# A change to a kernel

A Trainium2 kernel in raw Bass. Each change is traced through the code before it is run; then its result is given, and at the end why.

## The inputs

The reference program's inputs, by name, type and shape:

~~~text
x: float32 [1, 128, 256]
ctx_1024: float32 [1, 12544, 256]
fside_Bx16xSxS2_0: float32 [1, 16, 128, 12544]
mask_BxS2_bf1: bool [1, 12544]
L0_xattn_W_q: float32 [256, 256]
L0_xattn_W_k: float32 [256, 256]
L0_xattn_W_v: float32 [256, 256]
L0_attn_source_embedding: float32 [512, 256]
L0_attn_value_embedding: float32 [512, 256]
L0_attn_Wq: float32 [256, 1024]
L0_attn_bq: float32 [1024]
L0_attn_Wk: float32 [256, 1024]
L0_attn_bk: float32 [1024]
L0_attn_Wv: float32 [256, 1024]
L0_attn_bv: float32 [1024]
L0_attn_Wo: float32 [1024, 256]
L0_attn_bo: float32 [256]
L0_attn_ln_g: float32 [256]
L0_attn_ln_b: float32 [256]
L0_ffn_Wr: float32 [256, 8]
L0_ffn_Wg: float32 [8, 256, 512]
L0_ffn_Wu: float32 [8, 256, 512]
L0_ffn_Wd: float32 [8, 512, 256]
L0_ffn_Sg: float32 [256, 512]
L0_ffn_Su: float32 [256, 512]
L0_ffn_Sd: float32 [512, 256]
L1_xattn_Wq: float32 [256, 256]
L1_xattn_bq: float32 [256]
L1_xattn_Wk: float32 [256, 256]
L1_xattn_bk: float32 [256]
L1_xattn_Wv: float32 [256, 256]
L1_xattn_bv: float32 [256]
L1_xattn_Wo: float32 [256, 256]
L1_xattn_bo: float32 [256]
L1_attn_Win: float32 [256, 256]
L1_attn_bin_: float32 [256]
L1_attn_A_log: float32 [256, 64]
L1_attn_B: float32 [256, 64]
L1_attn_C: float32 [256, 64]
L1_attn_Dp: float32 [256]
L1_attn_dt: float32 [256]
L1_attn_Wout: float32 [256, 256]
L1_attn_bout: float32 [256]
L1_ffn_Wg: float32 [256, 8]
L1_ffn_bg: float32 [8]
L1_ffn_We: float32 [8, 256, 256]
L1_ffn_be: float32 [8, 256]
L2_xattn_Wq: float32 [256, 1024]
L2_xattn_Wk: float32 [256, 1024]
L2_xattn_Wv: float32 [256, 1024]
L2_xattn_Wo: float32 [1024, 256]
L2_attn_Wq: float32 [256, 16, 64]
L2_attn_Wkv_down: float32 [256, 64]
L2_attn_Wk_up: float32 [64, 16, 64]
L2_attn_Wv_up: float32 [64, 16, 64]
L2_attn_Wout: float32 [16, 64, 256]
L2_ffn_router_w: float32 [256, 16]
L2_ffn_router_b: float32 [16]
L2_ffn_w1: float32 [16, 256, 512]
L2_ffn_b1: float32 [16, 512]
L2_ffn_w2: float32 [16, 512, 256]
L2_ffn_b2: float32 [16, 256]
L3_xattn_Wq: float32 [256, 256]
L3_xattn_bq: float32 [256]
L3_xattn_Wk: float32 [256, 256]
L3_xattn_bk: float32 [256]
L3_xattn_Wv: float32 [256, 256]
L3_xattn_bv: float32 [256]
L3_xattn_Wo: float32 [256, 256]
L3_xattn_bo: float32 [256]
L3_attn_Wq: float32 [256, 256]
L3_attn_bq: float32 [256]
L3_attn_Wk: float32 [256, 256]
L3_attn_bk: float32 [256]
L3_attn_Wv: float32 [256, 256]
L3_attn_bv: float32 [256]
L3_attn_Wo: float32 [256, 256]
L3_attn_bo: float32 [256]
L3_ffn_Ws1: float32 [256, 1024]
L3_ffn_bs1: float32 [1024]
L3_ffn_Ws2: float32 [512, 256]
L3_ffn_bs2: float32 [256]
L3_ffn_We1: float32 [12, 256, 1536]
L3_ffn_be1: float32 [12, 1536]
L3_ffn_We2: float32 [12, 768, 256]
L3_ffn_be2: float32 [12, 256]
L3_ffn_Wr: float32 [256, 12]
L3_ffn_br: float32 [12]
~~~

## The kernel

This version passes the check below. Parts that the changes do not touch are left out, as marked.

~~~python
from contextlib import ExitStack, contextmanager
import numpy as np
import concourse.bass as bass
from concourse import mybir
F32 = mybir.dt.float32
BF16 = mybir.dt.bfloat16
U8 = mybir.dt.uint8
I32 = mybir.dt.int32
ALU = mybir.AluOpType
ACT = mybir.ActivationFunctionType
AX = mybir.AxisListType.X
P = 128
D = 256
KT = D // P
SK = 12544
HEADS = 16
CH = SK // P
# ... lines 18 to 33 left out
    def sb(self, name, shape, dt=F32):
        return self.ctx.enter_context(self.nc.sbuf_tensor(f"{self.name}_{name}", list(shape), dt))
# ... lines 36 to 44 left out
        ph = Phase(nc, ctx, name)
# ... lines 46 to 51 left out
def token_norm(nc, ph, com, xnT_ps, busy=18):
    stats, mv, rstd = ph.sb("stats", [P, 6]), ph.sb("mv", [P, 2]), ph.sb("rstd", [P, 1])
    norm_step, root_ready, xn_ready, xnT_in_psum, xnT_ready = (
        ph.sem(s) for s in ("norm_step", "root_ready", "xn_ready", "xnT_in_psum", "xnT_ready"))
# ... lines 56 to 80 left out
TURNS = 4
# ... lines 82 to 86 left out
        self.com, self.at = com, at
# ... lines 88 to 238 left out
        self.nc, self.com, self.a = nc, com, a
# ... lines 240 to 242 left out
        S = ph.sem
# ... lines 244 to 295 left out
def prepare_context(nc, com, a, scr):
    with phase(nc, "prep") as ph:
# ... lines 298 to 314 left out
        turn = ph.ps("turn", [P, TURNS, 512])
# ... lines 316 to 318 left out
        S = ph.sem
# ... lines 320 to 322 left out
        ctx_loaded, turn_in_psum, ctxT_stored = (
# ... lines 324 to 328 left out
        hi_ready, rest_ready, mid_ready, parts_ready = (
            S(s) for s in ("hi_ready", "rest_ready", "mid_ready", "parts_ready"))
        parts_stored = [S(f"parts_stored{i}") for i in range(2)]
        narrow_stored, held = S("narrow_values_stored"), S("held")
# ... lines 333 to 650 left out
def common(nc, ctx):
    class Shared:
        pass
    com, scr = Shared(), Shared()
    def sb(name, shape, dt=F32):
        return ctx.enter_context(nc.sbuf_tensor("all_" + name, shape, dt))
    com.x, com.xn, com.xnT = sb("x", [P, D]), sb("xn", [P, D]), sb("xnT", [P, KT, P])
    com.ident, com.identb = sb("ident", [P, P]), sb("identb", [P, P], BF16)
    com.S, com.mx0 = sb("S", [P, SK]), sb("mx0", [P, GRP])
    com.k_rev = sb("k_rev", [P, KT, P])
    scr.ctxT = nc.dram_tensor("scratch_ctxT", [P, KT, SK], F32).ap()
# ... lines 662 to 669 left out
def head_stream(nc, ph, com, heads, vw, att, v_src, q=None, k_half=None, k_loads=None, bias=None, ring=R, lag=LAG,
# ... lines 671 to 677 left out
    scores_ps = [ph.ps(f"scores{i}", [P, 512]) for i in range(2)] if q is not None or ctxT is not None else None
    out_ps = ph.ps("out", [P, 512])
    tiles = P // vw // 2 if vw < 64 else P // vw if vw < P else 1
    if tiles > 1:
        out_parts, select = ph.sb("out_parts", [P, P]), ph.sb("select", [P, vw])
        parts_ready, summed, cleared = ph.sem("parts_ready"), ph.sem("summed"), ph.sem("cleared")
# ... lines 684 to 686 left out
    S = ph.sem
    scores_full, scores_taken, negmax_ready, max_step = (
        S("scores_full"), S("scores_taken"), S("negmax_ready"), S("max_step"))
    exp_done, turned, weighed, rowsum_taken, out_step, out_taken = (
        S(s) for s in ("exp_done", "turned", "weighed", "rowsum_taken", "out_step", "out_taken"))
# ... lines 692 to 694 left out
    held, held_by_vector = S("held"), S("held_by_vector")
# ... lines 696 to 703 left out
    run.exp_done, run.out_taken, run.scores_full, run.negmax = exp_done, out_taken, scores_full, negmax
# ... lines 705 to 725 left out
    def load_head(sp, k, v, first=False):
# ... lines 727 to 738 left out
    def on_sync(sp):
        sp.sem_inc(scores_taken, 2)
        sp.sem_inc(weighed, ring)
        sp.sem_inc(rowsum_taken, 1)
        sp.sem_inc(out_taken, 1)
# ... lines 744 to 752 left out
    def scores(pe, h, c):
        if k_loads is not None and c % (GRP // 2) == 0:
            j = c // (GRP // 2)
            pe.wait_ge(k_loaded[j], (h + 1) * 16 * n_k)
        for b in (2 * c, 2 * c + 1):
            pe.wait_ge(scores_taken, h * 2 * GRP + b + 1)
            if ctxT is None:
                j, at = b // GRP, b % GRP
                nc.tensor.matmul(scores_ps[b % 2][:, 0:HB], q[:, bass.ds(h * P, P)],
                                 k_half[j][:, at * HB:(at + 1) * HB], start=True, stop=True).then_inc(scores_full, 1)
            else:
                for k in range(KT):
                    last = nc.tensor.matmul(scores_ps[b % 2][:, 0:HB], q_cur[:, k, :],
                                            ctxT[:, k, b * HB:(b + 1) * HB], start=(k == 0), stop=(k == KT - 1))
                last.then_inc(scores_full, 1)
    def turn(pe, h, c):
# ... lines 769 to 775 left out
    def weigh(pe, h, c):
# ... lines 777 to 780 left out
        if c == 0:
            pe.wait_ge(out_taken, h + 1)
# ... lines 783 to 793 left out
        last.then_inc(weighed, 1)
    def sum_tiles(pe, h):
        pe.wait_ge(parts_ready, h + 1)
        nc.tensor.matmul(sum_ps[:, 0:vw], out_parts[:, :], select[:, :], start=True, stop=True).then_inc(summed, 1)
    def tensor_head(pe, h, following):
        for c in range(GRP + lag):
            if c < GRP:
                turn(pe, h, c)
                if following:
                    scores(pe, h + 1, c)
            if c >= lag:
                weigh(pe, h, c - lag)
        if tiles > 1:
            sum_tiles(pe, h)
    def on_tensor(pe, before_scores=lambda pe, h: None):
        if tiles > 1:
            pe.wait_ge(cleared, 1)
        if more_scores:
            before_scores(pe, 0)
            for c in range(GRP):
                if ctx_loaded is not None and c % 2 == 0:
                    pe.wait_ge(ctx_loaded[c // 2], 16)
# ... lines 816 to 821 left out
    def copy_turned(eng, copy, h, c):
        eng.wait_ge(turned, h * GRP + c + 1)
        eng.wait_ge(weighed, h * GRP + c + 1)
# ... lines 825 to 840 left out
    def max_of(dve, h, rowmax_ap=None):
# ... lines 842 to 844 left out
        nc.vector.reduce_max(negmax[:, :], rowmax_ap, AX).then_inc(max_step, 1)
        dve.wait_ge(max_step, h + 1)
        nc.vector.tensor_scalar(negmax[:, :], negmax[:, :], -1.0, None, ALU.mult).then_inc(negmax_ready, 1)
    def leave(dve, h):
        dve.wait_ge(exp_done, h * GRP + GRP)
        nc.vector.reduce_sum(total[:, :], rowsum[:, :], AX).then_inc(rowsum_taken, 1)
# ... lines 851 to 853 left out
        dve.wait_ge(weighed, h * GRP + GRP + ring)
        product = out_ps
        if tiles > 1:
            product = sum_ps
            nc.vector.tensor_copy(out_parts[:, :], out_ps[:, 0:P]).then_inc(parts_ready, 1)
            dve.wait_ge(summed, h + 1)
        nc.vector.tensor_scalar(att[:, bass.ds(h * vw, vw)], product[:, 0:vw], inverse[:, 0:1], None,
                                ALU.mult).then_inc(out_taken, 1)
    def vector_head(dve, h, following):
        for c in range(GRP):
            if by[c] == "v":
                copy_turned(dve, nc.vector.tensor_copy, h, c)
            if following:
                take_scores(dve, h + 1, c)
        if following:
            max_of(dve, h + 1)
        leave(dve, h)
    def on_vector(dve):
        if tiles > 1:
            nc.vector.memset(out_ps[:, 0:P], 0.0)
            nc.vector.reduce_sum(select[:, :], com.ident[:, :].rearrange("p (a e) -> p e a", a=tiles)[:, 0:vw, :],
                                 AX).then_inc(cleared, 1)
# ... lines 876 to 885 left out
        dve.wait_ge(out_taken, heads + 1)
# ... lines 887 to 897 left out
    def on_scalar(act):
        if heads > 1:
            turn = 4
# ... lines 901 to 907 left out
def head_stream_turned(nc, ph, com, att, keys, q, sum_ps):
# ... lines 909 to 915 left out
    out_parts, select = ph.sb("out_parts", [P, P]), ph.sb("select", [P, VW])
    turned_ps = [ph.ps(f"turned{i}", [P, 1024]) for i in range(2)]
    scores_ps = [ph.ps(f"scores{i}", [P, 512]) for i in range(2)]
    out_ps = ph.ps("out", [P, 512])
    nmT_ps = sum_ps[:, 256:512].bitcast(BF16)
    S = ph.sem
    scores_full, scores_taken, nm_step, nm_ready, nmT_in_psum, q_ready = (
        S(s) for s in ("scores_full", "scores_taken", "nm_step", "nm_ready", "nmT_in_psum", "max_in_q"))
    turned_full, exp_done, weighed, parts_ready, summed, out_step, out_taken, cleared, held = (
        S(s) for s in ("turned_full", "exp_done", "weighed", "parts_ready", "summed", "out_step", "out_taken",
                       "cleared", "held"))
# ... lines 927 to 935 left out
    def on_sync(sp):
        sp.sem_inc(scores_taken, 2)
        sp.sem_inc(exp_done, 2)
        sp.sem_inc(weighed, ring)
        sp.sem_inc(parts_ready, 1)
# ... lines 941 to 953 left out
    def scores(pe, h, s, b):
        j, at = b // GRP, b % GRP
        if at == 0:
            pe.wait_ge(k_loaded[s][j], (h // 2 + 1 if isinstance(h, int) else h[0] + 1) * 16 * N_K)
        hh = h if isinstance(h, int) else h[0] * 2 + h[1]
        pe.wait_ge(scores_taken, hh * NB + b + 1)
        nc.tensor.matmul(scores_ps[b % 2][:, 0:HB], q[:, bass.ds(hh * P, P)],
                         kt[s][j][:, at * HB:(at + 1) * HB], start=True, stop=True).then_inc(scores_full, 1)
# ... lines 962 to 969 left out
    def weigh(pe, h, c):
        if c % (GRP // 2) == 0:
            pe.wait_ge(v_loaded[c // (GRP // 2)], h * 16 + 16)
        if c == 0:
            pe.wait_ge(parts_ready, h + 1)
        pe.wait_ge(exp_done, h * GRP + c + 1 + 2)
        for i in range(GC):
            k = c * GC + i
            at = k % tiles * (P // tiles)
            last = nc.tensor.matmul(out_ps[at:at + VW, 0:P], v_half[k // (CH // 2)][:, k % (CH // 2), :],
                                    pT[c % ring][:, i * P:(i + 1) * P], start=(k < tiles), stop=(k >= CH - tiles))
        last.then_inc(weighed, 1)
    def sum_tiles(pe, h):
        pe.wait_ge(parts_ready, h + 2)
        nc.tensor.matmul(sum_ps[:, 0:VW], out_parts[:, :], select[:, :], start=True, stop=True).then_inc(summed, 1)
# ... lines 985 to 1023 left out
    def take_scores(dve, h, b):
        dve.wait_ge(scores_full, h * NB + b + 1)
        nc.vector.reduce_max(rowmax[:, b:b + 1], scores_ps[b % 2][:, 0:HB], AX).then_inc(scores_taken, 1)
    def maxima(dve, h):
        n = 6
        dve.wait_ge(scores_taken, (h + 1) * NB + 2)
        nc.vector.reduce_max(nm[:, :], rowmax[:, :], AX).then_inc(nm_step, 1)
# ... lines 1031 to 1041 left out
    def leave_bank(dve, h):
        dve.wait_ge(weighed, h * GRP + GRP + ring)
        nc.vector.tensor_copy(out_parts[:, :], out_ps[:, 0:P]).then_inc(parts_ready, 1)
    def divide(dve, h):
        dve.wait_ge(summed, h + 1)
        nc.vector.reciprocal(inverse[:, :], sum_ps[:, VW - 1:VW]).then_inc(out_step, 1)
        dve.wait_ge(out_step, h + 1)
        nc.vector.tensor_scalar(att[:, bass.ds(h * 16, 16)], sum_ps[:, 0:16], inverse[:, 0:1], None,
                                ALU.mult).then_inc(out_taken, 1)
    def vector_head(dve, h, following, after, first):
        for c in range(GRP):
            if following:
                for b in range(first_bank[c], first_bank[c] + per_slot[c]):
                    take_scores(dve, h + 1, b)
            if c == 3 and not first:
                divide(dve, h - 1)
        if following:
            maxima(dve, h + 1)
            place_maxima(dve, h + 1)
        if after:
            for b in range(EARLY):
                take_scores(dve, h + 2, b)
        leave_bank(dve, h)
    def on_vector(dve):
        nc.vector.memset(out_ps[:, 0:P], 0.0)
        nc.vector.reduce_sum(select[:, :], com.ident[:, :].rearrange("p (a e) -> p e a", a=tiles)[:, 0:VW, :],
                             AX).then_inc(cleared, 1)
# ... lines 1069 to 1080 left out
        dve.wait_ge(out_taken, HEADS)
    def on_scalar(act):
        turn = 4
        with act.Fori(0, HEADS // turn) as g:
            for c in range(turn * GRP):
                act.wait_ge(turned_full, g * turn * GRP + c + 1)
                act.wait_ge(weighed, g * turn * GRP + c + 1)
# ... lines 1088 to 1091 left out
def l0_cross_attention(nc, com, a, scr, load_next):
    with phase(nc, "l0x") as ph:
        att = ph.sb("att", [P, D])
        attT = ph.sb("attT", [P, KT, P])
# ... lines 1096 to 1099 left out
        last_ps = ph.ps("last", [P, 512])
        wv_loaded, attT_in_psum, attT_ready, y_in_psum, x_ready = (
            ph.sem(s) for s in ("wv_loaded", "attT_in_psum", "attT_ready", "y_in_psum", "x_ready"))
        with nc.Block() as block:
# ... lines 1104 to 1109 left out
            def _(pe):
                run.on_tensor(pe)
                pe.wait_ge(run.out_taken, 2)
                for k in range(KT):
                    last = nc.tensor.transpose(last_ps[:, k * P:(k + 1) * P], att[:, k * P:(k + 1) * P], com.ident[:, :])
                last.then_inc(attT_in_psum, 1)
                pe.wait_ge(attT_ready, 1)
# ... lines 1117 to 1120 left out
                last.then_inc(y_in_psum, 1)
            @block.vector
            def _(dve):
                run.on_vector(dve)
                dve.wait_ge(attT_in_psum, 1)
                nc.vector.tensor_copy(attT[:, :, :].rearrange("p k n -> p (k n)"), last_ps[:, 0:D]).then_inc(attT_ready, 1)
                dve.wait_ge(y_in_psum, 1)
# ... lines 1128 to 1132 left out
def cross_attention_16(nc, com, a, scr, layer, begun, load_next, keys=None):
# ... lines 1134 to 1139 left out
    with phase(nc, n + "x") as ph:
        att = ph.sb("att", [P, D])
        attT = ph.sb("attT", [P, KT, P])
# ... lines 1143 to 1153 left out
        last_ps = ph.ps("last", [P, 512])
# ... lines 1155 to 1169 left out
        att_stored, att_read, att_ready, attT_in_psum, attT_ready, y_in_psum, x_step = (
            ph.sem(s) for s in ("att_stored", "att_read", "att_ready", "attT_in_psum", "attT_ready", "y_in_psum", "x_step"))
        rows_set = ph.sem("rows_set")
        with nc.Block() as block:
            @block.sync
            def _(sp):
# ... lines 1176 to 1179 left out
                if not masked:
                    sp.wait_ge(att_ready, 1)
                    sp.dma_start(scr.att1.rearrange("h t e -> t h e"),
                                 att[:, :].rearrange("t (h e) -> t h e", e=16)).then_inc(att_stored, 16)
                    sp.wait_ge(att_stored, 16)
                    sp.dma_start(att[:, :], scr.att1.rearrange("h (a b) e -> (h a) (b e)", b=16)).then_inc(att_read, 16)
            @block.tensor
            def _(pe):
# ... lines 1188 to 1218 left out
                last.then_inc(attT_in_psum, 1)
                pe.wait_ge(attT_ready, 1)
# ... lines 1221 to 1223 left out
                last.then_inc(y_in_psum, 1)
            @block.vector
            def _(dve):
# ... lines 1227 to 1251 left out
                nc.vector.tensor_tensor(att[:, :], att[:, :], bb["bv"][:, :], ALU.add).then_inc(att_ready, 1)
                dve.wait_ge(attT_in_psum, 1)
                nc.vector.tensor_copy(attT[:, :, :].rearrange("p k n -> p (k n)"), last_ps[:, 0:D]).then_inc(attT_ready, 1)
                nc.vector.tensor_tensor(com.x[:, :], com.x[:, :], bb["bo"][:, :], ALU.add).then_inc(x_step, 1)
                dve.wait_ge(x_step, 1)
                dve.wait_ge(y_in_psum, 1)
# ... lines 1258 to 1273 left out
def l2_cross_attention(nc, com, a, scr, ahead, spare, load_next):
    VW = 64
    W = HEADS * VW
    UNITS = 14
    SLOTS = 4
    def blocks_of(u):
        return 8 if u % 2 == 0 else 6
    def first_of(u):
        return u // 2 * 14 + u % 2 * 8
    def half_of(u):
        return blocks_of(u) // 2 * P
    with phase(nc, "l2x") as ph:
        S = ph.sem
        att = ph.sb("att", [P, W])
        ctx_loaded = ahead.loaded
        wk = ahead.wk
        q_all = ph.sb("q_all", [P, HEADS * P])
        keys = [spare[0][:, 0:512], ph.sb("keys", [P, 512])]
        out_parts = spare[1][:, 0:P]
        select = spare[1][:, P:P + VW]
# ... lines 1294 to 1299 stand in the diff
        ones, inverse = ph.sb("ones", [P, P]), ph.sb("inverse", [P, 1])
        scores_ps = [ph.ps(f"scores{i}", [P, 1024]) for i in range(2)]
        keys_ps = [ph.ps(f"key_bank{i}", [P, 512]) for i in range(2)]
        out_bank, misc = ph.ps("out", [P, 512]), ph.ps("misc", [P, 512])
        out_ps = out_bank[:, 0:P]
        top_ps, minus_ps, sum_ps, total_ps = (misc[:, n:n + w] for n, w in ((0, P), (P, P), (2 * P, VW), (3 * P, 1)))
        at = [0]
        def scratch(*shape):
            n = int(np.prod(shape))
            v = com.S[:, at[0]:at[0] + n]
            at[0] += n
            return v.rearrange("p (a b) -> p a b", a=shape[0])
        wq = scratch(KT, W)
        at[0] = 0
        wo, attT = scratch(8, D), scratch(8, P)
        def in_memory(u):
            n = first_of(u) * P
            return com.S[:, n:n + blocks_of(u) * P]
# ... lines 1318 to 1324 stand in the diff
        q_cur_ready, wk_cur_ready, keys_full, keys_copied = (
            S(s) for s in ("q_cur_ready", "wk_cur_ready", "keys_full", "keys_copied"))
        scores_full, maxed, stored, shifted, exp_done, weighed, added = (
# ... lines 1328 to 1335 stand in the diff
            @block.sync
            def _(sp):
                def load_values(h, odd, u, first=False):
                    j = (odd * UNITS + u) % SLOTS
                    if not first:
                        hold(sp, held, weighed, h * UNITS + u + 1 - SLOTS)
                    sp.dma_start(values[j][:, 0:blocks_of(u), :],
                                 scr.v["v2"][bass.ds(h, 1), :, first_of(u):first_of(u) + blocks_of(u), :]
                                 .rearrange("a p c e -> (a p) c e")).then_inc(v_loaded[j], 16)
                for odd in range(2):
                    for u in range(UNITS):
                        load_values(odd, odd, u, first=odd == 0 and u < SLOTS)
                with sp.Fori(1, HEADS // 2) as i:
# ... lines 1349 to 1357 stand in the diff
                def take_weights(h, odd):
                    nc.gpsimd.tensor_copy(wk_cur[odd][:, :, :], wk[:, :, bass.ds(h * VW, VW)]).then_inc(wk_cur_ready, 1)
                def take_query(h, odd):
                    nc.gpsimd.tensor_copy(q_cur[odd][:, :], q_all[:, bass.ds(h * P, P)]).then_inc(q_cur_ready, 1)
                def add(h, odd, u):
                    n = blocks_of(u) * P
                    hold(pool, held_by_pool, exp_done, h * UNITS + u + 1)
                    if u == 0:
                        nc.gpsimd.tensor_copy(sums[odd][:, 0:n], in_memory(u)).then_inc(added, 1)
                    else:
                        pool.wait_ge(added, h * UNITS + u)
                        nc.gpsimd.tensor_tensor(sums[odd][:, 0:n], sums[odd][:, 0:n], in_memory(u),
                                                ALU.add).then_inc(added, 1)
                def pool_head(h, odd, more=True, first=False):
                    if more:
                        pool.wait_ge(keys_full, (h + 1) * UNITS)
                        take_weights(h + 2, odd)
                        pool.wait_ge(scores_full, (h + 1) * UNITS)
                        take_query(h + 2, odd)
                    if not first:
                        pool.wait_ge(blocks_summed, h - 1)
                    for u in range(UNITS):
                        add(h, odd, u)
                nc.gpsimd.memset(ones[:, :], 1.0).then_inc(ones_set, 1)
                pool.wait_ge(wk_loaded, 16)
                for h in range(2):
                    take_weights(h, h)
                pool.wait_ge(q_ready, 2)
                for h in range(2):
                    take_query(h, h)
                for h in range(2):
                    pool_head(h, h, first=True)
# ... lines 1390 to 1397 stand in the diff
                    if u == 0:
                        pe.wait_ge(wk_cur_ready, h + 1)
                    if not (first and u < 2):
                        pe.wait_ge(keys_copied, h * UNITS + u - 1)
                    n = half_of(u)
                    for k in range(KT):
                        for half in range(2):
                            c = u % 2 * 1024 + half * n
                            last = nc.tensor.matmul(keys_ps[u % 2][half * VW:(half + 1) * VW, 0:n], wk_cur[odd][:, k, :],
                                                    ahead.piece[u // 2][:, k, c:c + n],
                                                    start=(k == 0), stop=(k == KT - 1))
                    last.then_inc(keys_full, 1)
                def scores(h, odd, u, first=False):
                    if u == 0:
                        pe.wait_ge(q_cur_ready, h + 1)
                    pe.wait_ge(keys_copied, h * UNITS + u + 1)
                    if not (first and u < 2):
                        pe.wait_ge(stored, h * UNITS + u - 1)
                    for i in range(blocks_of(u) // 2):
                        for half in range(2):
                            rows = slice(half * VW, (half + 1) * VW)
                            c = half * 512 + i * P
                            last = nc.tensor.matmul(scores_ps[u % 2][:, c:c + P], keys[u % 2][rows, i * P:(i + 1) * P],
                                                    q_cur[odd][rows, :], start=True, stop=True)
                    last.then_inc(scores_full, 1)
                def weigh(pair, odd, u):
                    h = pair * 2 + odd
                    m = odd * UNITS + u
                    pe.wait_ge(v_loaded[m % SLOTS], (pair * (2 * UNITS // SLOTS) + m // SLOTS + 1) * 16)
                    if u == 0 and not (isinstance(h, int) and h == 0):
                        pe.wait_ge(parts_ready, h)
                    pe.wait_ge(exp_done, h * UNITS + u + 1)
                    for i in range(blocks_of(u)):
                        k = first_of(u) + i
                        row = k % 2 * VW
                        last = nc.tensor.matmul(out_ps[row:row + VW, :], values[m % SLOTS][:, i, :],
                                                com.S[:, k * P:(k + 1) * P], start=(k < 2), stop=(k >= CH - 2))
                    last.then_inc(weighed, 1)
                def turn_top(h):
                    pe.wait_ge(top_ready, h + 1)
                    pe.wait_ge(out_taken, h)
                    nc.tensor.transpose(top_ps, top[:, :], com.ident[:, :]).then_inc(top_turned, 1)
                def spread_largest(h):
                    pe.wait_ge(diagonal_ready, h + 1)
                    nc.tensor.matmul(minus_ps, ones[:, :], diagonal[:, :], start=True, stop=True).then_inc(minus_full, 1)
                def sum_parts(h):
                    pe.wait_ge(parts_ready, h + 1)
# ... lines 1445 to 1454 stand in the diff
                        if u < 2 and not (first or second):
# ... lines 1456 to 1473 stand in the diff
                    for k in range(KT):
                        for half in range(2):
                            last = nc.tensor.matmul(scores_ps[h // 8][half * VW:(half + 1) * VW, h % 8 * P:(h % 8 + 1) * P],
                                                    wq[:, k, h * VW:(h + 1) * VW], com.xnT[:, k, :],
                                                    start=(k == 0), stop=(k == KT - 1))
                    if h % 8 == 7:
                        last.then_inc(q_in_psum, 1)
# ... lines 1481 to 1521 stand in the diff
                    dve.wait_ge(largest_ready, h + 1)
                    nc.vector.tensor_scalar(diagonal[:, :], com.ident[:, :], largest[:, 0:1], -1.0,
                                            ALU.mult, ALU.mult).then_inc(diagonal_ready, 1)
                def shift(h, u):
                    if u == 0:
                        dve.wait_ge(minus_ready, h + 1)
                    dve.wait_ge(stored, h * UNITS + u + 1)
                    part = in_memory(u).rearrange("p (b t) -> p b t", t=P)
                    nc.vector.tensor_tensor(part, part, minus[:, :].unsqueeze(1).to_broadcast([P, blocks_of(u), P]),
                                            ALU.add).then_inc(shifted, 1)
                def leave_parts(h):
                    dve.wait_ge(weighed, (h + 1) * UNITS)
                    nc.vector.tensor_copy(out_parts[:, :], out_ps).then_inc(parts_ready, 1)
                def sum_of(h, odd):
                    dve.wait_ge(added, (h + 1) * UNITS)
                    nc.vector.reduce_sum(sum_of_blocks[:, :], sums[odd][:, :].rearrange("p (b t) -> p t b", t=P),
                                         AX).then_inc(blocks_summed, 1)
                def divide(h):
                    dve.wait_ge(summed, h + 1)
                    nc.vector.reciprocal(inverse[:, :], total_ps).then_inc(inverse_ready, 1)
                    dve.wait_ge(inverse_ready, h + 1)
                    nc.vector.tensor_scalar(att[:, bass.ds(h * VW, VW)], sum_ps, inverse[:, 0:1], None,
                                            ALU.mult).then_inc(out_taken, 1)
                def vector_head(h, odd, first=False, second=False, last=False):
                    if not first:
                        take_largest(h - 1)
                    for u in range(UNITS):
                        if not last:
                            take_max(h, u)
                        if not first:
                            if u == 0:
                                shift(h - 1, 0)
                                if not second:
                                    leave_parts(h - 2)
                                shift(h - 1, 1)
                                if not second:
                                    sum_of(h - 2, odd)
                            elif u + 1 < UNITS:
# ... lines 1560 to 1567 stand in the diff
                                     AX).then_inc(cleared, 1)
                for i in range(2):
                    dve.wait_ge(q_in_psum, i + 1)
                    nc.vector.tensor_scalar(q_all[:, i * 1024:(i + 1) * 1024], scores_ps[i][:, :], 0.125, None,
                                            ALU.mult).then_inc(q_ready, 1)
                nc.vector.sem_inc(out_taken, 1)
                vector_head(0, 0, first=True)
                vector_head(1, 1, second=True)
# ... lines 1576 to 1587 stand in the diff
            @block.scalar
            def _(act):
                def copy_keys(h, u, first=False):
                    act.wait_ge(keys_full, h * UNITS + u + 1)
                    if not (first and u < 2):
                        act.wait_ge(scores_full, h * UNITS + u - 1)
                    n = half_of(u)
                    nc.scalar.copy(keys[u % 2][:, 0:n], keys_ps[u % 2][:, 0:n]).then_inc(keys_copied, 1)
                def store_scores(h, u, first=False):
                    act.wait_ge(maxed, h * UNITS + u + 1)
                    if not first:
                        act.wait_ge(weighed, (h - 1) * UNITS + u + 1)
                        act.wait_ge(added, (h - 1) * UNITS + u + 1)
                    nc.scalar.copy(in_memory(u).rearrange("p (a n) -> p a n", a=2),
                                   by_halves(scores_ps[u % 2][:, :], u)).then_inc(stored, 1)
# ... lines 1603 to 1610 left out
                def scalar_head(h, first=False, second=False, last=False, before_last=False):
                    for u in range(UNITS):
                        if u == 0:
                            if not (first or second):
                                exponential(h - 2, UNITS - 1)
                            if not first:
                                store_scores(h - 1, UNITS - 2, first=second)
# ... lines 1618 to 1646 left out
def gate_steps(nc, ph, com, E, top, eps=0.0, tau=None):
# ... lines 1648 to 1690 left out
    def __init__(self, nc, ph, com, at, name, E, router, ups, down, router_bias=None, up_bias=None, down_bias=None, shared=None):
# ... lines 1692 to 1743 left out
def experts(nc, com, a, name, begun, top, hid, act_func, act_at, lin_at=None, U=1, T=4, eps=0.0, tau=None,
# ... lines 1745 to 1751 left out
    with phase(nc, name) as ph:
        S = ph.sem
# ... lines 1754 to 1761 left out
        out_ps = [ph.ps(f"out{i}", [P, 512]) for i in range(2)]
        misc_ps = ph.ps("misc", [P, 512])
# ... lines 1764 to 1779 left out
        small_loaded, held = begun.small_loaded, S("held")
# ... lines 1781 to 1789 left out
        with nc.Block() as block:
# ... lines 1791 to 1832 left out
            def _(pe):
# ... lines 1834 to 1863 left out
                if down_bias is not None:
                    pe.wait_ge(gates_ready, 1)
                    nc.tensor.transpose(misc_ps[0:E, 0:P], gates[:, :], com.ident[:, :]).then_inc(gatesT_in_psum, 1)
# ... lines 1867 to 1913 left out
            def accumulate(dve, m, o, last_unit, gate):
# ... lines 1915 to 1917 left out
                if gate is None:
                    nc.vector.tensor_tensor(acc[:, :], out_ps[o][:, 0:D], acc[:, :], ALU.add).then_inc(acc_done, 1)
# ... lines 1920 to 1923 left out
            def _(dve):
# ... lines 1925 to 1932 left out
                if up_bias is not None:
# ... lines 1934 to 1936 left out
                    nc.vector.tensor_copy(biasT[:, :], out_ps[0][:, 0:n_rows]).then_inc(bias_ready, 1)
# ... lines 1938 to 1942 left out
                with dve.Fori(0, E // EU) as g:
                    def weighed(j):
# ... lines 1945 to 1977 left out
def l1_experts(nc, com, a, begun, load_next):
    E, OT = a["L1_ffn_We"].shape[0], a["L1_ffn_We"].shape[1] // P
    with phase(nc, "l1f") as ph:
        S = ph.sem
# ... lines 1982 to 1986 left out
        misc_ps = ph.ps("misc", [P, 512])
# ... lines 1988 to 1994 left out
        with nc.Block() as block:
# ... lines 1996 to 1999 left out
            def _(pe):
# ... lines 2001 to 2027 left out
                nc.tensor.transpose(misc_ps[0:E, 0:P], gates[:, :], com.ident[:, :]).then_inc(gatesT_in_psum, 1)
# ... lines 2029 to 2055 left out
class FewKeys:
    def __init__(self, nc, ph, com, keys, width, qm, kT, v, mask):
        self.nc, self.ph, self.com, self.keys, self.width = nc, ph, com, keys, width
# ... lines 2059 to 2063 left out
        S = ph.sem
# ... lines 2065 to 2070 left out
        self.attT = ph.sb("attT", [P, HEADS * width // P, P])
        if not self.wide:
            self.att = ph.sb("att", [P, HEADS * width])
# ... lines 2074 to 2077 left out
    def on_tensor(self, pe):
        nc = self.nc
        def scores(r):
            if r >= 2:
                pe.wait_ge(self.masked, r - 1)
            for j in range(self.per):
                h = r * self.per + j
                last = nc.tensor.matmul(self.s_ps[r % 2][:, j * self.keys:(j + 1) * self.keys], self.qm[:, h, :],
                                        self.kT[:, h // self.tile_heads, :], start=True, stop=True)
            last.then_inc(self.scores_full, 1)
        def turn(r):
# ... lines 2089 to 2095 left out
        def weigh(r):
# ... lines 2097 to 2125 left out
        pe.wait_ge(self.attT_ready, 2 if self.wide else 1)
    def on_vector(self, dve):
        nc, per, keys = self.nc, self.per, self.keys
        steps = 0
        def maximum(r):
# ... lines 2131 to 2137 left out
            nc.vector.reduce_max(self.big[:, cols], self.e[r][:, :].rearrange("p (h s) -> p h s", h=per),
                                 AX).then_inc(self.max_step, 1)
            dve.wait_ge(self.max_step, 2 * r + 1)
            nc.vector.tensor_scalar(self.big[:, cols], self.big[:, cols], -1.0, None, ALU.mult).then_inc(self.max_step, 1)
        def normalise(r):
            cols = slice(r * per, (r + 1) * per)
            dve.wait_ge(self.exp_done, r + 1)
            nc.vector.reciprocal(self.total[:, cols], self.total[:, cols]).then_inc(self.inverse_ready, 1)
            dve.wait_ge(self.inverse_ready, r + 1)
# ... lines 2147 to 2196 left out
        S = ph.sem
# ... lines 2198 to 2271 left out
def l2_attention(nc, com, a, begun, load_next):
    W, LD = 64, a["L2_attn_Wkv_down"].shape[1]
    AW = HEADS * W
    NT = AW // P
    with phase(nc, "l2a") as ph:
        S = ph.sem
        wq, wd, wk, wv, loaded = begun.wq, begun.wd, begun.wk, begun.wv, begun.loaded
        wo = ph.sb("wo", [P, NT, D])
# ... lines 2280 to 2287 left out
        wo_loaded, rows_made, mask_made, latent_full, latT_ready, q_full, k_full, v_full = (
# ... lines 2289 to 2368 left out
        S = ph.sem
# ... lines 2370 to 2473 left out
def l0_attention(nc, com, a, begun, load_next):
    W = 64
    VW = W + 1
    AW = HEADS * W
    NT, ST = AW // P, a["L0_attn_source_embedding"].shape[0] // P
    TILES = ST + 1
    Q = ST
    with phase(nc, "l0a") as ph:
        S = ph.sem
# ... lines 2483 to 2485 left out
        wo = ph.sb("wo", [P, NT, D])
# ... lines 2487 to 2494 left out
        over, att = ph.sb("over", [P, NT, 2, 1]), ph.sb("att", [P, AW])
        probs = [feature[:, i, :] for i in range(4)]
        attT = feature[:, 4, :].rearrange("p (t n) -> p t n", n=P)
        pair = [ph.ps(f"pair{i}", [P, 1024]) for i in range(4)]
# ... lines 2499 to 2501 left out
        scores_ps = pair[0:2]
        out_ps, y_ps = [halves[2][0], halves[3][0]], halves[3][1]
# ... lines 2504 to 2515 left out
        ones_set, scores_full, exp_done, out_full, over_ready, out_taken, att_turned, attT_ready = (
            S(s) for s in ("ones_set", "scores_full", "exp_done", "out_full", "over_ready", "out_taken", "att_turned",
                           "attT_ready"))
        with nc.Block() as block:
# ... lines 2520 to 2529 left out
            def _(pe):
# ... lines 2531 to 2575 left out
                def scores(r):
                    if r >= 2:
                        pe.wait_ge(exp_done, r - 1)
                    for s in range(ST):
                        last = nc.tensor.matmul(scores_ps[r % 2][:, s * 2 * P:(s + 1) * 2 * P], kT[:, r, s * P:(s + 1) * P],
                                                qm[:, 2 * r:2 * r + 2, :].rearrange("p h n -> p (h n)"),
                                                start=True, stop=True)
                    last.then_inc(scores_full, 1)
                def weigh(r):
                    pe.wait_ge(exp_done, r + 1)
                    if r >= 2:
                        pe.wait_ge(out_taken, r - 1)
                    for j in range(2):
                        h = 2 * r + j
                        for s in range(ST):
                            last = nc.tensor.matmul(out_ps[r % 2][:, j * VW:(j + 1) * VW],
                                                    probs[r % 4][:, (2 * s + j) * P:(2 * s + j + 1) * P],
                                                    v[:, s, h * VW:(h + 1) * VW], start=(s == 0), stop=(s == ST - 1))
                    last.then_inc(out_full, 1)
# ... lines 2595 to 2642 left out
            def _(dve):
                def shift(i):
                    m = "q" if i == Q else "k"
                    dve.wait_ge(w_loaded[m], 32)
                    for half in range(2):
                        c = slice(half * 512, (half + 1) * 512)
                        dve.wait_ge(product_full, 2 * i + half + 1)
                        nc.vector.tensor_tensor(feature[:, i, c], product_ps[i % 2][half][:, :], bias[m][:, c],
                                                ALU.add).then_inc(z_ready, 1)
                    dve.wait_ge(z_ready, 2 * (i + 1))
                    if i >= 2:
                        dve.wait_ge(squares_summed, i - 1)
                    nc.vector.tensor_scalar(low[i % 2][:, :], feature[:, i, :], 0.0, None, ALU.min).then_inc(low_ready, 1)
# ... lines 2656 to 2747 left out
        com, scr = common(nc, ctx)
# ... lines 2749 to 2815 left out
~~~

## The check

Each version is built for the chip and then run in the instruction-level simulator with its race detector on. The run must end, and the outputs must be finite and agree with the reference within bounds. A version can fail by a data race, a semaphore race, a deadlock, NaN or inf, wrong values, a read of memory that it has not written, or a refusal by the build. The simulator fills memory that was never written with NaN and refuses most reads of bytes that still belong to an earlier tile.

## Change 1, to the kernel above

~~~diff
--- before.py
+++ after.py
@@ -1294,6 +1294,7 @@
         wk_cur = [spare[1][:, n:n + P].rearrange("p (k e) -> p k e", k=KT) for n in (2 * P, 3 * P)]
         q_cur = [ph.sb(f"q_cur{i}", [P, P]) for i in range(2)]
         values = [ph.sb(f"values{j}", [P, 8, VW]) for j in range(SLOTS)]
+        top_of_first, top_of_last = (ph.sb(f"top_of_{n}", [P, P]) for n in ("first", "last"))
         tops, top = ph.sb("tops", [P, 1024]), ph.sb("top", [P, P])
         sums, sum_of_blocks = [ph.sb(f"sums{i}", [P, 1024]) for i in range(2)], ph.sb("sum_of_blocks", [P, P])
         largest, diagonal, minus = ph.sb("largest", [P, 1]), ph.sb("diagonal", [P, P]), ph.sb("minus", [P, P])
@@ -1318,7 +1319,7 @@
         def by_halves(ap, u):
             return ap.rearrange("p (a n) -> p a n", a=2)[:, :, 0:half_of(u)]
         norm_vector, norm_scalar, norm_tensor = token_norm(
-            nc, ph, com, keys_ps[0][:, 0:D].rearrange("p (k n) -> p k n", k=KT))
+            nc, ph, com, misc[:, 0:D].rearrange("p (k n) -> p k n", k=KT), busy=0)
         wq_loaded, wk_loaded = ahead.wq_loaded, ahead.wk_loaded
         q_in_psum, q_ready, cleared, ones_set = S("q_in_psum"), S("q_ready"), S("cleared"), S("ones_set")
         v_loaded = [S(f"v_loaded{j}") for j in range(SLOTS)]
@@ -1328,8 +1329,8 @@
             S(s) for s in ("scores_full", "maxed", "stored", "shifted", "exp_done", "weighed", "added"))
         top_ready, top_turned, largest_ready, diagonal_ready, minus_full, minus_ready = (
             S(s) for s in ("top_ready", "top_turned", "largest_ready", "diagonal_ready", "minus_full", "minus_ready"))
-        parts_ready, blocks_summed, summed, inverse_ready, out_taken, held, held_by_pool = (
-            S(s) for s in ("parts_ready", "blocks_summed", "summed", "inverse_ready", "out_taken", "held", "held_by_pool"))
+        parts_ready, blocks_summed, summed, inverse_ready, out_taken, held, held_by_pool, folded = (
+            S(s) for s in ("parts_ready", "blocks_summed", "summed", "inverse_ready", "out_taken", "held", "held_by_pool", "folded"))
         wo_loaded, attT_in_psum, attT_ready, y_in_psum, x_ready = (
             S(s) for s in ("wo_loaded", "attT_in_psum", "attT_ready", "y_in_psum", "x_ready"))
         with nc.Block() as block:
@@ -1349,9 +1350,9 @@
                     for odd in range(2):
                         for u in range(UNITS):
                             load_values(i * 2 + odd, odd, u)
-                sp.wait_ge(weighed, HEADS * UNITS - 4)
+                sp.wait_ge(added, HEADS * UNITS - 10)
+                sp.dma_start(wo, a["L2_xattn_Wo"].rearrange("(k p) n -> p k n", p=P)).then_inc(wo_loaded, 16)
                 sp.wait_ge(added, HEADS * UNITS - 4)
-                sp.dma_start(wo, a["L2_xattn_Wo"].rearrange("(k p) n -> p k n", p=P)).then_inc(wo_loaded, 16)
                 load_next(sp)
             @block.gpsimd
             def _(pool):
@@ -1390,8 +1391,7 @@
                 with pool.Fori(1, HEADS // 2 - 1) as i:
                     for odd in range(2):
                         pool_head(i * 2 + odd, odd)
-                for odd in range(2):
-                    pool_head(HEADS - 2 + odd, odd, more=False)
+                pool_head(HEADS - 2, 0, more=False)
             @block.tensor
             def _(pe):
                 def key_product(h, odd, u, first=False):
@@ -1445,10 +1445,39 @@
                     nc.tensor.matmul(sum_ps, out_parts[:, :], select[:, :], start=True, stop=True)
                     pe.wait_ge(blocks_summed, h + 1)
                     nc.tensor.matmul(total_ps, sum_of_blocks[:, :], ones[:, 0:1], start=True, stop=True).then_inc(summed, 1)
+                def weigh_last(u):
+                    weigh(HEADS // 2 - 1, 1, u)
+                    for i in range(blocks_of(u)):
+                        k = first_of(u) + i
+                        last = nc.tensor.matmul(total_ps, com.S[:, k * P:(k + 1) * P], ones[:, 0:1],
+                                                start=(k == 0), stop=(k == CH - 1))
+                    last.then_inc(added, 1)
+                def sum_last():
+                    pe.wait_ge(parts_ready, HEADS)
+                    nc.tensor.matmul(sum_ps, out_parts[:, :], select[:, :], start=True, stop=True).then_inc(summed, 1)
                 def tensor_head(pair, odd, first=False, second=False, last=False):
                     h = pair * 2 + odd
                     if last:
+                        weigh(pair - 1, 0, UNITS - 2)
                         turn_top(h - 1)
+                        weigh(pair - 1, 0, UNITS - 1)
+                        spread_largest(h - 1)
+                        sum_parts(h - 2)
+                        pe.wait_ge(out_taken, h)
+                        for u in range(UNITS):
+                            weigh_last(u)
+                            if u == 6:
+                                for e in range(7):
+                                    turn = nc.tensor.transpose(scores_ps[0][:, e * P:(e + 1) * P],
+                                                               att[:, e * P:(e + 1) * P], com.ident[:, :])
+                                turn.then_inc(attT_in_psum, 1)
+                            if u == 10:
+                                pe.wait_ge(attT_ready, 1)
+                                pe.wait_ge(wo_loaded, 16)
+                                for e in range(7):
+                                    nc.tensor.matmul(keys_ps[0][:, 0:D], attT[:, e, :], wo[:, e, :],
+                                                     start=(e == 0), stop=False)
+                        return
                     for u in range(UNITS):
                         if u == 1 and not first:
                             spread_largest(h - 1)
@@ -1456,18 +1485,21 @@
                             weigh(pair - 1, odd, u + UNITS - 2)
                         elif u >= 2 and not first:
                             weigh(pair - 1 + odd, 1 - odd, u - 2)
-                        if not last:
-                            if u + 1 < UNITS:
-                                if first and u % 2 == 1:
-                                    pe.wait_ge(ctx_loaded[(u + 1) // 2], 16)
+                        if u + 1 < UNITS:
+                            if first and u % 2 == 1:
+                                pe.wait_ge(ctx_loaded[(u + 1) // 2], 16)
+                            if not (first and u == 0):
                                 key_product(h, odd, u + 1, first)
-                            elif second is not None:
-                                key_product(h + 1, 1 - odd, 0)
-                            if u == 0 and not first:
-                                turn_top(h - 1)
-                            scores(h, odd, u, first)
+                        elif second is not None:
+                            key_product(h + 1, 1 - odd, 0)
+                        if u == 0 and not first:
+                            turn_top(h - 1)
+                        scores(h, odd, u, first)
                         if u == 3 and not (first or second):
                             sum_parts(h - 2)
+                pe.wait_ge(ctx_loaded[0], 16)
+                key_product(0, 0, 0, first=True)
+                key_product(0, 0, 1, first=True)
                 norm_tensor(pe)
                 pe.wait_ge(wq_loaded, 16)
                 for h in range(HEADS):
@@ -1481,41 +1513,42 @@
                 pe.wait_ge(cleared, 1)
                 pe.wait_ge(ones_set, 1)
                 pe.wait_ge(q_ready, 2)
-                pe.wait_ge(ctx_loaded[0], 16)
-                key_product(0, 0, 0, first=True)
                 tensor_head(0, 0, first=True)
                 tensor_head(0, 1, second=True)
-                with pe.Fori(1, HEADS // 2 - 1) as i:
-                    tensor_head(i, 0)
-                    tensor_head(i, 1)
+                with pe.Fori(0, 2) as i:
+                    for n in range(3):
+                        tensor_head(i * 3 + (n + 1), 0)
+                        tensor_head(i * 3 + (n + 1), 1)
                 tensor_head(HEADS // 2 - 1, 0)
                 tensor_head(HEADS // 2 - 1, 1, second=None)
                 tensor_head(HEADS // 2, 0, last=True)
-                for u in range(UNITS - 2, UNITS):
-                    weigh(HEADS // 2 - 1, 1, u)
-                sum_parts(HEADS - 1)
+                sum_last()
                 pe.wait_ge(out_taken, HEADS + 1)
-                for e in range(8):
-                    last = nc.tensor.transpose(scores_ps[0][:, e * P:(e + 1) * P], att[:, e * P:(e + 1) * P], com.ident[:, :])
-                last.then_inc(attT_in_psum, 1)
-                pe.wait_ge(attT_ready, 1)
-                pe.wait_ge(wo_loaded, 16)
-                for e in range(8):
-                    last = nc.tensor.matmul(keys_ps[0][:, 0:D], attT[:, e, :], wo[:, e, :], start=(e == 0), stop=(e == 7))
-                last.then_inc(y_in_psum, 1)
+                nc.tensor.transpose(scores_ps[1][:, 0:P], att[:, 7 * P:8 * P], com.ident[:, :]).then_inc(attT_in_psum, 1)
+                pe.wait_ge(attT_ready, 2)
+                nc.tensor.matmul(keys_ps[0][:, 0:D], attT[:, 7, :], wo[:, 7, :], start=False, stop=True).then_inc(y_in_psum, 1)
             @block.vector
             def _(dve):
                 def take_max(h, u):
                     dve.wait_ge(scores_full, h * UNITS + u + 1)
                     if u == 0:
                         nc.vector.tensor_copy(tops[:, :], scores_ps[0][:, :]).then_inc(maxed, 1)
+                    elif u == UNITS - 1:
+                        nc.vector.tensor_reduce(top_of_last[:, :], by_halves(scores_ps[1][:, :], u)
+                                                .rearrange("p a (b t) -> p t a b", t=P),
+                                                mybir.AxisListType.XY, ALU.max).then_inc(maxed, 1)
                     else:
                         dve.wait_ge(maxed, h * UNITS + u)
                         nc.vector.tensor_tensor(by_halves(tops[:, :], u), by_halves(scores_ps[u % 2][:, :], u),
                                                 by_halves(tops[:, :], u), ALU.max).then_inc(maxed, 1)
                 def top_of_blocks(h):
+                    dve.wait_ge(maxed, (h + 1) * UNITS - 1)
+                    nc.vector.reduce_max(top_of_first[:, :], tops[:, :].rearrange("p (b t) -> p t b", t=P),
+                                         AX).then_inc(folded, 1)
+                def top_of_head(h):
+                    dve.wait_ge(folded, h + 1)
                     dve.wait_ge(maxed, (h + 1) * UNITS)
-                    nc.vector.reduce_max(top[:, :], tops[:, :].rearrange("p (b t) -> p t b", t=P), AX).then_inc(top_ready, 1)
+                    nc.vector.tensor_tensor(top[:, :], top_of_first[:, :], top_of_last[:, :], ALU.max).then_inc(top_ready, 1)
                 def take_largest(h):
                     dve.wait_ge(top_turned, h + 1)
                     nc.vector.reduce_max(largest[:, :], top_ps, AX).then_inc(largest_ready, 1)
@@ -1560,8 +1593,12 @@
                                 shift(h - 1, u + 1)
                             if u == 3 and not second:
                                 divide(h - 2)
+                            if u == UNITS - 2 and not last:
+                                top_of_blocks(h)
+                        elif u == UNITS - 2:
+                            top_of_blocks(h)
                     if not last:
-                        top_of_blocks(h)
+                        top_of_head(h)
                 norm_vector(dve)
                 nc.vector.memset(out_ps, 0.0)
                 nc.vector.reduce_sum(select[:, :], com.ident[:, :].rearrange("p (a e) -> p e a", a=2),
@@ -1576,12 +1613,22 @@
                 with dve.Fori(1, HEADS // 2) as i:
                     vector_head(i * 2, 0)
                     vector_head(i * 2 + 1, 1)
-                vector_head(HEADS, 0, last=True)
+                take_largest(HEADS - 1)
+                leave_parts(HEADS - 2)
+                for u in range(4):
+                    shift(HEADS - 1, u)
+                sum_of(HEADS - 2, 0)
+                divide(HEADS - 2)
+                for u in range(4, UNITS):
+                    shift(HEADS - 1, u)
+                dve.wait_ge(attT_in_psum, 1)
+                nc.vector.tensor_copy(attT[:, 0:7, :].rearrange("p a b -> p (a b)"),
+                                      scores_ps[0][:, 0:7 * P]).then_inc(attT_ready, 1)
                 leave_parts(HEADS - 1)
-                sum_of(HEADS - 1, 1)
+                dve.wait_ge(added, HEADS * UNITS)
                 divide(HEADS - 1)
-                dve.wait_ge(attT_in_psum, 1)
-                nc.vector.tensor_copy(attT.rearrange("p a b -> p (a b)"), scores_ps[0][:, :]).then_inc(attT_ready, 1)
+                dve.wait_ge(attT_in_psum, 2)
+                nc.vector.tensor_copy(attT[:, 7, :], scores_ps[1][:, 0:P]).then_inc(attT_ready, 1)
                 dve.wait_ge(y_in_psum, 1)
                 nc.vector.tensor_tensor(com.x[:, :], keys_ps[0][:, 0:D], com.x[:, :], ALU.add).then_inc(x_ready, 1)
                 dve.wait_ge(x_ready, 1)
~~~

### Trace

1. Hunks, in order.
- New SBUF tiles `top_of_first`, `top_of_last`, each [P, P] fp32, 512 bytes per partition.
- The norm's PSUM target moves from `keys_ps[0]` to `misc[:, 0:256]`, with `busy=0`.
- New semaphore `folded`.
- Sync: the `wo` load waits `added` >= 214 and its `weighed` wait goes; `load_next` waits `added` >= 220.
- Pool: head 15's additions go.
- PE: `weigh_last` accumulates head 15's total in `total_ps` and increments `added`. There is a new `last` branch, 7+1 output transposes and a split output product. Key products 0 and 1 move before the norm, and the Fori becomes 2 x 3 pairs.
- DVE: unit 13's maximum goes to `top_of_last`; `top_of_blocks`/`top_of_head` are split; the tail is written out with `leave_parts(14)` before any `shift(15, u)`.

2. Start. `key_product(0,0,0)` and `(0,0,1)` write `keys_ps[0]` and `keys_ps[1]`, both from `piece[0]`, after `ctx_loaded[0]`. Unit 0 waits `wk_cur_ready` 1, which Pool increments after `wk_loaded` alone, so no cycle with the norm appears. The head skips unit 1 through `if not (first and u == 0)`. Unit 2 waits `keys_copied` >= 1. The norm's bank is now `misc`, disjoint from both key banks. The body of `token_norm` under `busy=0` is left out.

3. Is a maximum lost or stale? Units 0..12 go to `tops`; `top_of_blocks(h)` waits `maxed` >= 14h+13, exactly those. Unit 13 reads [P, 128, 2, 3] and reduces two axes to [P, 128]. `top_of_head` waits `folded` h+1 and `maxed` 14h+14. For head 0 the call sits in `elif u == UNITS - 2`, for later heads inside the `not first` branch. Head h+1 overwrites `tops` after the `folded` wait, and `top_of_last` after `take_largest(h)`, whose `top_turned` wait follows `top_ready`. This closes.

4. PE loop: i=0 gives pairs 1, 2, 3 and i=1 gives 4, 5, 6; pair 7 follows. That is the old range. `key_product(14)`, `key_product(15)` and their scores keep their order.

5. Two engines now increment `added`. Pool ends at 15*14 = 210. PE's first increment follows `sum_parts(14)`, which waits `blocks_summed` 15, and `sum_of(14)` waits `added` 210. So PE counts 211..224 strictly after Pool. DVE's last wait, 224, is PE's final one. No ambiguous wait.

6. `wo` occupies `com.S[:, 0:2048]`, blocks 0..15, units 0..2. `added` 214 means units 0..3 were read by both PE products. `attT` occupies columns 2048..3071, blocks 16..23, units 2 and 3; its first write follows the transposes after unit 6. Both are free. The seven transposed blocks hold heads 0..13, and `out_taken` 16 covers head 14 too.

7. `scores_ps[0]` at unit 6 of head 15: its last reader on ScalarE is `store_scores(15, 12)`, at u=0 of the last `scalar_head`, ahead of head 15's exponentials. PE has waited `exp_done` 217. The Trainium skill gives ScalarE's queue as strict FIFO, and the code relies on a later instruction's increment covering earlier ones in `memset(out_ps)` followed by `cleared`. The rest of `scalar_head` is left out, but the printed start supports that order.

8. `total_ps` accumulates from k=0 to k=97 in `misc`. Does another start in that bank fall inside? `sum_last` comes after the loop, and `divide(14)` has finished by `pe.wait_ge(out_taken, h)` with h=16. The start in `sum_last` clears bits, not data. `keys_ps[0]` keeps its open group over e=0..6, and only e=7 follows. Both hold.

9. The tail's `misc` bank before that. PE order: `weigh(14,12)`, `turn_top(15)`, `weigh(14,13)`, `spread_largest(15)`, `sum_parts(14)`. `spread_largest` writes `minus_ps` (`misc` columns 128..255) and increments `minus_full` to 16. Some engine copies it to `minus` and increments `minus_ready`. The printed DVE sequence goes from `take_largest` to `shift` with no copy, and the Trainium skill's PSUM page says GpSimd and DMA cannot read PSUM, so the reader is ScalarE in the omitted lines, after `minus_full`.

10. What holds back PE's next write to `misc`, `matmul(sum_ps, out_parts, select)`? Only `parts_ready` >= 15. In the old order, `shift(h - 1, 0)` waited `minus_ready` and came before `leave_parts(h - 2)` on DVE, so `parts_ready` implied that `minus_ps` had been read. The new tail is:
`take_largest(HEADS - 1)`
`leave_parts(HEADS - 2)`
`for u in range(4): shift(HEADS - 1, u)`
`leave_parts(14)` waits only `weighed` 210, which PE gives before `spread_largest`. So `parts_ready` becomes 15 with no dependence on `minus_ready`.

11. Is there another guard? `blocks_summed` 15 does depend on the shifts and so on `minus_ready`, but in `sum_parts` that wait stands after the `sum_ps` matmul. `turn_top`'s `out_taken` 15 is head 13's divide. `diagonal_ready` 16 precedes the spread. None orders ScalarE's read of `minus_ps` before the `sum_ps` write. DVE's copy of `out_ps` starts about when PE starts the spread matmul, so `parts_ready` and `minus_full` arrive close together.

12. Columns 128..255 and 256..319 are disjoint bytes, but both lie in the one 2 KiB `misc` bank, on all quadrants. The Trainium skill's PSUM page says a TensorE write and a ScalarE read in the same bank and quadrant collide even at disjoint columns. Elsewhere the code orders this bank: `turn_top` waits `out_taken` before writing other columns than `divide` reads.

13. Other tail waits: `divide(14)` follows `summed` 15, the shifts follow `stored`, and `leave_parts(15)` waits `weighed` 224. `attT_ready` 2 precedes the final product. No cycle.

14. Ranking: the one fault found is the unordered ScalarE read of `minus_ps` against PE's `sum_ps` write in head 15's start. The missing order holds on every schedule; an actual overlap depends on timing. Values, memory reuse and the shared `added` count close. The forecast is a PSUM bank conflict reported as a data race.

Verdict before the run: it fails with a data race (chance of passing: 17 in 100).

### Result

The version failed with a data race.

~~~text
PsumBankConflict: PSUM bank conflict (core 0): Activation READ(l2x_misc) and the earlier PE WRITE(l2x_misc) both use PSUM bank 7, partitions 0-31, and nothing orders them: the earlier instruction is PE instruction #9788 and engine Activation is only synchronized with PE instructions through #9787.
Prior Instruction I-10689 :  PE Matmult wait:S[l2x_parts_ready]>=15 out=[dt.float32@l2x_misc_set+256:[[512, 128], [1, 64]]] in=[dt.float32@early_nat_out_set+128:[[512, 128], [1, 64]], dt.float32@early_nat_out_set:[[512, 128], [1, 128]]] start_tensor_calc=True stop_tensor_calc=True tile_size=(128, 128) tile_position=(0, 0) 
Current Instruction I-12271 : ACT TensorCopy wait:S[l2x_shifted]>=210 out=[dt.float32@l2x_minus_set:[[128, 128], [1, 128]]] in=[dt.float32@l2x_misc_set+128:[[512, 128], [1, 128]]]  update:S[l2x_minus_ready]++1
~~~

## Trying a fix

Steps 10 to 12 found this: Activation's TensorCopy is the `minus_ps` read from `misc` column 128, and PE #9788, waiting `parts_ready` >= 15, is the earlier `sum_ps` write at column 256. The `last` branch must supply `minus_ready` 16 before `sum_parts(14)`; waiting there keeps the rewritten DVE order.

~~~diff
--- before.py
+++ after.py
@@ -1463,4 +1463,5 @@
                         weigh(pair - 1, 0, UNITS - 1)
                         spread_largest(h - 1)
+                        pe.wait_ge(minus_ready, h)
                         sum_parts(h - 2)
                         pe.wait_ge(out_taken, h)
~~~

With h = 16 the wait counts head 15's copy, so the read ends before the `sum_ps` write. It adds no cycle: `sum_parts(14)` already waits `blocks_summed` 15, which follows the shifts and therefore `minus_ready` 16, and only a matmul without an increment stands before that wait. The risk left is a second fault hidden behind this one, in the left-out lines of `scalar_head`, in the norm under `busy=0`, or in `load_next`. Chance of passing: 86 in 100.

The patched version passed the check.

The run confirms that, with `pe.wait_ge(minus_ready, h)` at h = 16, the race is gone, no deadlock follows and the values agree; the patched version was not run on a chip. It cures the fault and gives up just the overlap of the `sum_ps` matmul with ScalarE's read, which the bank forbids. The same wait on DVE before `leave_parts(HEADS - 2)` is another place. No hunk of the change was tested alone.

## Why change 1 failed

The rule is in the Trainium skill's page PSUM — Partial Sum Buffer: two engines may not access one bank and quadrant at once, even at disjoint columns. Before the change, `shift(h - 1, 0)`, which waits `minus_ready`, stood ahead of `leave_parts(h - 2)` on DVE, so `parts_ready` implied the read.

A chip is exposed as well: the page measured `PSUM_COLLISION` and wrong read data for overlapping accesses of this kind. The overlap itself was not run.

The trace in hindsight. Steps 9, 10, 11 and 12 decided it and hold. Recounted: `weighed` 210, `added` 210 then 224, `wo` wait 214, `exp_done` 217 at unit 6, `out_taken` 16 covering head 14. The message settles step 9's inference that ScalarE reads `minus_ps`, which rested on left-out lines, and step 10's claim about the one wait on the write. Step 5's shared count is safe because PE's increments come after the ones that the waits for 210 counted. Step 7's ScalarE order rests partly on left-out lines, and step 11's "arrive close together" is a timing guess. Step 2 left the body of `token_norm` open. The trace named no second fault, and the patched version showed none.

To carry over. When a semaphore-raising instruction moves ahead of one that waited on another engine's PSUM read, check whether the next writer of that bank still has a wait implying the read, disjoint columns included.
